# A change to a kernel

A Trainium2 kernel in raw Bass. Each change is traced through the code before it is run; then its result is given, and at the end why.

## The inputs

From the reference program:

~~~python
kernel_name = 'mk_gps_d1_gnn_r64_7f28a4'
~~~

The reference program's inputs, by name, type and shape:

~~~text
x: float32 [10000, 512]
src: int32 [12500]
dst: int32 [12500]
L0_gnn_W1: float32 [512, 1024]
L0_gnn_a_src1: float32 [4, 256]
L0_gnn_a_dst1: float32 [4, 256]
L0_gnn_b1: float32 [1024]
L0_gnn_W2: float32 [1024, 1024]
L0_gnn_a_src2: float32 [4, 256]
L0_gnn_a_dst2: float32 [4, 256]
L0_gnn_b2: float32 [1024]
L0_gnn_Wfc: float32 [1024, 512]
L0_gnn_bfc: float32 [512]
L0_mix_qkv_w: float32 [1536, 512]
L0_mix_qkv_b: float32 [1536]
L0_mix_out_w: float32 [512, 512]
L0_mix_out_b: float32 [512]
L0_mix_ln_gamma: float32 [512]
L0_mix_ln_beta: float32 [512]
L0_ffn_Wr: float32 [512, 8]
L0_ffn_br: float32 [8]
L0_ffn_W1: float32 [8, 512, 32]
L0_ffn_b1: float32 [8, 32]
L0_ffn_W2: float32 [8, 32, 512]
L0_ffn_b2: float32 [8, 512]
~~~

## The kernel

This version passes the check below. Parts that the changes do not touch are left out, as marked.

~~~python
import concourse.bass as bass
from concourse import mybir
from contextlib import ExitStack
f32 = mybir.dt.float32
f32r = mybir.dt.float32r
bf16 = mybir.dt.bfloat16
i32 = mybir.dt.int32
ALU = mybir.AluOpType
ACT = mybir.ActivationFunctionType
AX = mybir.AxisListType
P = 128
N = 10000
D = 512
HC = 1024
HEADS = 4
C = HC // HEADS
NT = -(-N // P)
LAST = N - (NT - 1) * P
NPAD = NT * P
HALF = 2 * C + 2 * HEADS
ALS, ALD = 2 * C, 2 * C + HEADS
ALS2, DEN = HALF + 2 * C, HALF + 2 * C + HEADS
ROW = 2 * HALF
# ... lines 24 to 26 left out
EP, EK = 125, 100
SLOTS = 64
NITEMS = -(-(NT + (EP * EK) // SLOTS + 4) // 4) * 4
IG = NITEMS // 4
PADSLOT = 16384 * 256 + 255
NEG = -1.0e30
# ... lines 33 to 39 left out
assert NITEMS % 4 == 0 and IG <= P
def head_at(h):
    return h * C if h < 2 else HALF + (h - 2) * C
def chunk_at(k):
    return k * P if k < 4 else HALF + (k - 4) * P
# ... lines 45 to 51 left out
    def mark(self, ins):
        ins.then_inc(self.sem, 1)
        self.n += 1
    def sync(self):
        self.eng.wait_ge(self.sem, self.base + self.n)
    def link(self, ins):
        self.mark(ins)
        self.sync()
def semaphores(nc, stack, suffix=""):
# ... lines 61 to 64 left out
    def sem(name):
        taken.append(nc.alloc_semaphore(name + suffix))
# ... lines 67 to 69 left out
def wait_apart(e, sem, value, carrier):
    e.wait_ge(sem, value)
    e.sem_inc(carrier, 1)
def build(nc, x, src, dst, W1, as1, ad1, b1, W2, as2, ad2, b2, Wfc, bfc, qkv_w, qkv_b, out_w, out_b,
# ... lines 74 to 77 left out
    slots = nc.dram_tensor("slot_table", (NITEMS * SLOTS, 1), i32)
    keep = ExitStack()
    with keep:
        def ksb(name, shape, dt=f32):
            return keep.enter_context(nc.sbuf_tensor(name, shape, dt))
        K = {}
        K["ident"] = ksb("ident", [P, P])
# ... lines 85 to 88 left out
        K["items"] = ksb("items", [1, 2 * NITEMS], i32)
        K["nitems"] = ksb("nitems", [1, 2], i32)
        K["iota"] = ksb("iota_node", [P, P])
        K["slot_src"] = ksb("slot_src", [2 * SLOTS, NITEMS], i32)
        K["slot_dst"] = ksb("slot_dst", [2 * SLOTS, NITEMS])
# ... lines 94 to 110 left out
def edges(nc, K, pre, src, dst, dram):
    with ExitStack() as st:
        def sb(name, shape, dt=f32):
            return st.enter_context(nc.sbuf_tensor(name, shape, dt))
# ... lines 115 to 122 left out
        iop = K["iota"]
        oh = sb("edge_in_tile", [EP, NT, EK], bf16)
        ol = sb("loop_in_tile", [EP, NT, EK], bf16)
        on = sb("at_node", [EP, EK, P], bf16)
        rk = sb("rank", [P, NT, EK])
        low = sb("earlier", [P, P], bf16)
        one = sb("ones_b", [P, P], bf16)
# ... lines 130 to 137 left out
        row = sb("item_row", [1, NITEMS])
        first = sb("item_first", [1, NITEMS])
        par = sb("item_parity", [1, NITEMS])
        offl = sb("item_base", [1, NITEMS])
        nn = sb("n_items_f", [1, 2])
        ni = sb("n_items_i", [1, 2], i32)
        pad = sb("pad_slots", [P, NITEMS * SLOTS // P], i32)
        zr = sb("zero_row", [P, NT])
        psa = [st.enter_context(nc.psum_tensor(f"ps_rank{i}", [P, 5 * EK], f32)) for i in range(2)]
        psb = [st.enter_context(nc.psum_tensor(f"ps_total{i}", [P, 5 * EK], f32)) for i in range(2)]
        psl = st.enter_context(nc.psum_tensor("ps_loops", [P, NT], f32))
        psi = st.enter_context(nc.psum_tensor("ps_items", [1, NITEMS], f32))
# ... lines 150 to 156 left out
        def _(e):
# ... lines 158 to 160 left out
            for h in range(2):
                e.dma_start(pre["w1"][:, :, h * HALF:h * HALF + 2 * C],
                            pre["src"]["w1"][:, h * 2 * C:(h + 1) * 2 * C].rearrange("(k p) n -> p k n", p=P)).then_inc(pre["loaded"], 16)
            for j, a in enumerate(pre["src"]["att"]):
                e.dma_start(pre["att"][:, j, :], a.rearrange("(o h) c -> o (h c)", o=1).to_broadcast([P, HC])).then_inc(pre["loaded"], 16)
# ... lines 166 to 170 left out
        def _(e):
            pc = Chain(e, pool)
            e.memset(pad[:, :], PADSLOT).then_inc(pads, 1)
            pc.mark(e.memset(K["ident"][:, :], 0.0))
# ... lines 175 to 179 left out
            pc.mark(e.affine_select(out=K["ident"][:, :], in_=K["ident"][:, :], compare_op=ALU.not_equal,
# ... lines 181 to 188 left out
            pc.mark(e.iota(iot[:, :], pattern=[[1, NT]], base=0, channel_multiplier=0,
                           allow_small_or_imprecise_dtypes=True))
            pc.mark(e.iota(iop[:, :], pattern=[[1, P]], base=0, channel_multiplier=0,
                           allow_small_or_imprecise_dtypes=True))
            pc.mark(e.iota(itp[:, :], pattern=[[IG, 4]], base=0, channel_multiplier=1,
                           allow_small_or_imprecise_dtypes=True))
            pc.mark(e.iota(par[:, :].rearrange("p (a b) -> p a b", b=2), pattern=[[0, NITEMS // 2], [1, 2]],
# ... lines 196 to 199 left out
        def _(e):
# ... lines 201 to 206 left out
            c.mark(e.tensor_tensor(ed[:, :], se[:, :], de[:, :], ALU.not_equal))
# ... lines 208 to 218 left out
            e.tensor_tensor(oh[:, :, :], iot[0:EP, :].unsqueeze(2).to_broadcast([EP, NT, EK]),
                            te[:, :].unsqueeze(1).to_broadcast([EP, NT, EK]), ALU.is_equal).then_inc(onehots, 1)
            e.tensor_tensor(ol[:, :, :], iot[0:EP, :].unsqueeze(2).to_broadcast([EP, NT, EK]),
                            tl[:, :].unsqueeze(1).to_broadcast([EP, NT, EK]), ALU.is_equal).then_inc(onehots, 1)
            e.tensor_tensor(on[:, :, :], iop[0:EP, :].unsqueeze(1).to_broadcast([EP, EK, P]),
                            lf[:, :].unsqueeze(2).to_broadcast([EP, EK, P]), ALU.is_equal).then_inc(onehots, 1)
            for j, (a, b) in enumerate(chunks):
                w = (b - a) * EK
                e.wait_ge(mm_done, j + 1)
                c.link(e.tensor_tensor_scan(rk[:, a:b, :].rearrange("p a b -> p (a b)"),
                                            wrap[:, 0:b - a, :].rearrange("p a b -> p (a b)"),
                                            psb[j % 2][:, 0:w], 0.0, ALU.mult, ALU.add))
# ... lines 231 to 235 left out
            c.link(e.tensor_scalar(cnt[:, :], cnt[:, :], float(SLOTS - 1), None, ALU.add))
# ... lines 237 to 242 left out
            c.link(e.tensor_scalar(base[:, :], base[:, :], float(SLOTS), None, ALU.mult))
            c.link(e.tensor_tensor(rk[0:EP, :, :], rk[0:EP, :, :],
                                   base[0:EP, :].unsqueeze(2).to_broadcast([EP, NT, EK]), ALU.add))
            c.link(e.tensor_tensor(rk[0:EP, :, :], rk[0:EP, :, :], oh[:, :, :], ALU.mult))
            c.link(e.tensor_reduce(pf[:, :], rk[0:EP, :, :].rearrange("p t k -> p k t"), axis=AX.X, op=ALU.add))
# ... lines 248 to 250 left out
            for g in range(4):
                c.link(e.tensor_scalar(cmp_[:, :], end[:, :], itp[:, g:g + 1], None, ALU.is_le))
                c.link(e.reduce_sum(tlt[:, g:g + 1], cmp_[:, :], axis=AX.X))
# ... lines 254 to 256 left out
            c.mark(e.tensor_copy(K["items"][:, 0:NITEMS], row[:, :]))
            c.link(e.memset(first[:, :], 1.0))
            c.link(e.tensor_tensor(first[:, 1:NITEMS], row[:, 1:NITEMS], row[:, 0:NITEMS - 1], ALU.not_equal))
# ... lines 260 to 263 left out
            c.link(e.tensor_copy(K["items"][:, NITEMS:2 * NITEMS], offl[:, :]))
# ... lines 265 to 270 left out
        def _(e):
            e.wait_ge(consts, 1)
            e.wait_ge(onehots, 1)
            for j, (a, b) in enumerate(chunks):
# ... lines 275 to 278 left out
                e.matmul(psb[j % 2][:, 0:w], one[0:EP, :], m, start=True, stop=True)
# ... lines 280 to 285 left out
            for g in range(4):
                last = e.matmul(psi[:, g * IG:(g + 1) * IG], tlt[0:IG, g:g + 1], K["ident"][0:IG, 0:IG],
                                start=True, stop=True)
            last.then_inc(items_row, 1)
def dense_in(nc, K, pre, wq, x, qkv_b, gamma, beta, dram):
    with ExitStack() as st:
        def sb(name, shape, dt=f32):
            return st.enter_context(nc.sbuf_tensor(name, shape, dt))
# ... lines 294 to 299 left out
def weights_in(nc, K, pre, st, w1, wkv, bkv, wq, qkv_b, gamma, beta):
    def sb(name, shape, dt=f32):
        return st.enter_context(nc.sbuf_tensor(name, shape, dt))
# ... lines 303 to 310 left out
    psb = [st.enter_context(nc.psum_tensor(f"ps_wb{i}", [P, D], f32)) for i in range(2)]
# ... lines 312 to 320 left out
    def _(e):
        for t, s in ((gc, gamma), (bc, beta), (qb, qkv_b[0:D])):
            e.dma_start(t[:, :], s.rearrange("(k p) -> p k", p=P), allow_slow_non_contiguous=True).then_inc(small_in, 16)
        e.dma_start(kvb[:, :], qkv_b[D:3 * D].rearrange("(o c) -> o c", o=1).to_broadcast([P, 2 * D])).then_inc(small_in, 16)
# ... lines 325 to 343 left out
    def _(e):
        for n, (b, k) in enumerate(BLOCKS):
            if n >= 2:
                e.wait_ge(taken, n - 1)
            for j in range(4):
                last = e.transpose(pst[n % 2][:, j * P:(j + 1) * P], qs[:, 4 * b + j, k * P:(k + 1) * P], K["ident"][:, :])
# ... lines 350 to 352 left out
        for b in range(2):
            for k in range(KD):
                e.matmul(psb[b][:, :], brep[:, k, :], raw[:, k, (b + 1) * D:(b + 2) * D], start=(k == 0), stop=(k == KD - 1))
# ... lines 356 to 360 left out
    def _(e):
        c = Chain(e, dv)
        for k in range(KD):
            c.link(e.tensor_tensor(paired(tmp[:, 1, k % 2, :]), halves(w1s[:, k, :]), paired(arep[:, 1, :]), ALU.mult))
            c.mark(e.reduce_sum(w1s[:, k, ALD:HALF], tmp[:, 1, k % 2, :].rearrange("p (h c) -> p h c", h=HEADS), axis=AX.X))
            e.wait_ge(pool_prod, k + 1)
            e.reduce_sum(w1s[:, k, ALS:ALD], tmp[:, 0, k % 2, :].rearrange("p (h c) -> p h c", h=HEADS), axis=AX.X).then_inc(folded, 1)
# ... lines 368 to 372 left out
        c.link(e.tensor_copy(w1s[:, :, ALS2:DEN], w1s[:, :, ALS:ALD]))
        for lo, hi in ((ALS, HALF), (ALS2, DEN)):
            c.mark(e.tensor_copy(w1[:, 0, :, lo:hi], w1s[:, :, lo:hi]))
        c.sync()
        for lo, hi in ((ALS, HALF), (ALS2, DEN)):
            c.mark(e.tensor_tensor(w1[:, 1, :, lo:hi], w1s[:, :, lo:hi], w1[:, 0, :, lo:hi].bitcast(f32), ALU.subtract))
        e.wait_ge(small_in, 64)
        e.tensor_copy(brep[:, :, :], bc[:, :].unsqueeze(2).to_broadcast([P, KD, P])).then_inc(rep_ready, 1)
# ... lines 381 to 385 left out
        for b in range(2):
            c.mark(e.tensor_tensor(bkv[:, b * D:(b + 1) * D], kvb[:, b * D:(b + 1) * D], psb[b][:, :], ALU.add))
        c.link(e.tensor_tensor(K["bq"][:, :], qb[:, :], psq[:, :], ALU.add))
def tiles_in(nc, K, st, w1, wkv, bkv, x, dram):
    def sb(name, shape, dt=f32):
        return st.enter_context(nc.sbuf_tensor(name, shape, dt))
# ... lines 392 to 410 left out
    names = ("var_ready roots_ready scales_ready xn_ready x_turned hi_ready lo_ready h_done h_taken den_ready "
             "k_done v_done k_taken v_taken kexp_ready kv_ready kvt_done kvt_taken x_free ho_free "
             "a_dve bn_seen slot_free slot_copied").split()
    S = {n: sem(n) for n in names}
# ... lines 415 to 419 left out
    def _(e):
        with e.Fori(0, TRIPS) as t:
            it = e.snap(t)
            for p in range(2):
                i = it * 2 + p
                e.wait_ge(S["xn_ready"], i + 1)
                e.dma_start(xb[:, p, :], x[bass.ds(i * P, P), :]).then_inc(x_in[p], 16)
# ... lines 427 to 430 left out
    def _(e):
        with e.Fori(0, EK // 2) as t:
            it = e.snap(t)
            for p in range(2):
                k = it * 2 + p
                e.tensor_copy(idx[:, p, 0:1], K["pos"][0:EP, bass.ds(k, 1)]).then_inc(S["slot_copied"], 1)
                e.tensor_copy(idx[:, p, 1:2], K["val"][0:EP, bass.ds(k, 1)]).then_inc(S["slot_copied"], 1)
                wait_apart(e, S["slot_copied"], k * 2 + 2, S["slot_free"])
                e.indirect_dma_start(out=dram["slots"].ap(), out_offset=bass.IndirectOffsetOnAxis(ap=idx[:, p, 0:1], axis=0),
                                     in_=idx[:, p, 1:2], in_offset=None, bounds_check=NITEMS * SLOTS - 1,
# ... lines 441 to 443 left out
    def _(e):
# ... lines 445 to 449 left out
        def normalise(i, p):
# ... lines 451 to 454 left out
            e.activation(xn[:, :], xb[:, p, :], ACT.Identity, bias=K["stat"][:, bass.ds(i, 1), 1],
                         scale=K["stat"][:, bass.ds(i, 1), 0]).then_inc(S["xn_ready"], 1)
# ... lines 457 to 460 left out
        def body(i, it, p, ahead=True):
# ... lines 462 to 465 left out
            q = K["stat"][:, bass.ds(i, 1), 2]
# ... lines 467 to 475 left out
            e.wait_ge(S["den_ready"], i + 1)
            e.dma_start(dram["h1t"].ap()[bass.ds(i * P, P), :], ho[:, p, :]).then_inc(h_out[p], 16)
# ... lines 478 to 487 left out
    def _(e):
        c = Chain(e, S["a_dve"])
        def stats(i, it, p):
# ... lines 491 to 499 left out
            s = K["stat"][:, bass.ds(i, 1), :]
            c.mark(e.tensor_copy(K["stat"][:, bass.ds(i, 1), 2], sq[:, 1:2]))
            c.link(e.reciprocal(K["stat"][:, bass.ds(i, 1), 0], sq[:, 0:1]))
            e.scalar_tensor_tensor(K["stat"][:, bass.ds(i, 1), 1], mv[:, 0:1], -1.0, K["stat"][:, bass.ds(i, 1), 0],
# ... lines 504 to 507 left out
        def body(i, it, p, ahead=True):
# ... lines 509 to 511 left out
            e.tensor_copy(ho[:, p, DEN:ROW], K["den0"][:, bass.ds(i, 1)].to_broadcast([P, HEADS])).then_inc(S["den_ready"], 1)
# ... lines 513 to 554 left out
    def _(e):
# ... lines 556 to 558 left out
        def turn(i):
            e.wait_ge(S["xn_ready"], i + 3)
            e.wait_ge(S["lo_ready"], i + 1)
            for k in range(KD):
                last = e.transpose(pst[:, k * P:(k + 1) * P], xn[:, k * P:(k + 1) * P], K["ident"][:, :])
# ... lines 564 to 606 left out
def gat_weights(nc, K, st, layer, w, bcol, bias, W, att_s, att_d, dram):
    def sb(name, shape, dt=f32):
        return st.enter_context(nc.sbuf_tensor(f"{name}{layer}", shape, dt))
# ... lines 610 to 614 left out
    raw = sb("slots_raw", [IG, 4, SLOTS], i32)
    si, di = sb("slots_src_i", [IG, 4, SLOTS], i32), sb("slots_dst_i", [IG, 4, SLOTS], i32)
    sf = sb("slots_f", [IG, 2, 4, 2, SLOTS])
    ps = [st.enter_context(nc.psum_tensor(f"ps_slots{layer}{i}", [2 * SLOTS, NITEMS], f32)) for i in range(2)]
# ... lines 619 to 628 left out
    def _(e):
        if layer == 1:
            e.dma_start(raw[:, :, :], dram["slots"].ap().rearrange("(g i s) o -> i g (s o)", i=IG, s=SLOTS)).then_inc(s_in, 16)
            for j, a in enumerate((att_s, att_d)):
                e.dma_start(arep[:, j, :], a.rearrange("(o h) c -> o (h c)", o=1).to_broadcast([P, HC])).then_inc(a_in, 16)
# ... lines 634 to 639 left out
        for k in range(KH):
            e.wait_ge(w_in[k], 16)
            e.activation(product_part(w[:, 0, k, :]), product_part(ws[:, k, :]), ACT.Copy).then_inc(w_hi, 1)
    def low(e, k):
        return e.tensor_tensor(product_part(w[:, 1, k, :]), product_part(ws[:, k, :]), product_part(w[:, 0, k, :]).bitcast(f32),
                               ALU.subtract)
    @block.gpsimd
    def _(e):
        if layer == 1:
            e.wait_ge(a_in, 32)
        for k in range(KH):
            if layer == 1:
                e.wait_ge(w_in[k], 16)
                if k >= 2:
                    e.wait_ge(folded, k - 1)
                e.tensor_tensor(paired(tmp[:, 0, k % 2, :]), halves(ws[:, k, :]), paired(arep[:, 0, :]), ALU.mult).then_inc(pool_prod, 1)
            if k % 2 == 0:
                e.wait_ge(w_hi, k + 1)
                low(e, k).then_inc(pool_lo, 1)
        e.wait_ge(pool_lo, KH // 2)
    @block.vector
    def _(e):
        c = Chain(e, dv)
        if layer == 1:
            e.wait_ge(s_in, 16)
            c.mark(e.tensor_scalar(si[:, :, :], raw[:, :, :], 8, None, ALU.arith_shift_right))
            c.mark(e.tensor_scalar(di[:, :, :], raw[:, :, :], 255, None, ALU.bitwise_and))
            c.sync()
            for h in range(2):
                c.mark(e.tensor_scalar(sf[:, 0, :, h, :], si[:, :, :], 2.0, float(h), ALU.mult, ALU.add))
                c.mark(e.tensor_copy(sf[:, 1, :, h, :], di[:, :, :]))
            c.sync()
            e.engine_nop().then_inc(parts, 1)
            e.wait_ge(turned, 1)
            c.mark(e.tensor_copy(K["slot_src"][:, :], ps[0][:, :]))
            c.mark(e.tensor_copy(K["slot_dst"][:, :], ps[1][:, :]))
            e.wait_ge(a_in, 32)
        for k in range(KH):
            if layer == 1:
                e.wait_ge(w_in[k], 16)
                c.link(e.tensor_tensor(paired(tmp[:, 1, k % 2, :]), halves(ws[:, k, :]), paired(arep[:, 1, :]), ALU.mult))
                c.mark(e.reduce_sum(ws[:, k, ALD:HALF], tmp[:, 1, k % 2, :].rearrange("p (h c) -> p h c", h=HEADS), axis=AX.X))
                e.wait_ge(pool_prod, k + 1)
                e.reduce_sum(ws[:, k, ALS:ALD], tmp[:, 0, k % 2, :].rearrange("p (h c) -> p h c", h=HEADS), axis=AX.X)\
                 .then_inc(folded, 1)
            if k % 2:
                e.wait_ge(w_hi, k + 1)
                c.mark(low(e, k))
        if layer == 1:
            e.wait_ge(folded, KH)
            c.sync()
            c.link(e.tensor_copy(ws[:, :, ALS2:DEN], ws[:, :, ALS:ALD]))
            for lo, hi in ((ALS, HALF), (ALS2, DEN)):
                c.mark(e.tensor_copy(w[:, 0, :, lo:hi], ws[:, :, lo:hi]))
            c.sync()
            for lo, hi in ((ALS, HALF), (ALS2, DEN)):
                c.mark(e.tensor_tensor(w[:, 1, :, lo:hi], ws[:, :, lo:hi], w[:, 0, :, lo:hi].bitcast(f32), ALU.subtract))
        c.sync()
    @block.tensor
    def _(e):
        if layer == 1:
            e.wait_ge(parts, 1)
            for j in range(2):
                for g in range(4):
                    last = e.matmul(ps[j][:, g * IG:(g + 1) * IG], sf[:, j, g, :, :].rearrange("i h s -> i (h s)"),
                                    K["ident"][0:IG, 0:IG], start=True, stop=True)
            last.then_inc(turned, 1)
def gat_items(nc, K, st, layer, w, bcol, table, result):
    def sb(name, shape, dt=f32):
        return st.enter_context(nc.sbuf_tensor(f"{name}{layer}", shape, dt))
    sem = semaphores(nc, st, str(layer))
    def ps(name, rows=P):
        return st.enter_context(nc.psum_tensor(f"{name}{layer}", [rows, D], f32))
    first = layer == 1
    OW = ROW if first else D
    SH = HEADS * SLOTS
    state = sb("state", [P, 4, ROW])
    flat = state[:, :, :].rearrange("p a b -> p (a b)")
# ... lines 718 to 729 stand in the diff
    ee = sb("exponents", [P, SH + HEADS])
    ex = sb("weights", [P, SH + HEADS])
    dn = sb("den_part", [P, 3, HEADS])
    cs = sb("base_scale", [P, HEADS])
    pr = sb("alpha", [P, 2, 2, SLOTS])
    pt = sb("alpha_t", [P, 2 * P])
    ff = sb("features_t", [P, 2, D])
    ft = sb("features_t_parts", [P, 2, 2, HC], f32r)
# ... lines 738 to 744 stand in the diff
    tab, res = table.ap(), result.ap()
    half_rows = tab.rearrange("n (a b) -> (n a) b", a=2)
    block = st.enter_context(nc.Block())
    def pairs(e):
        return e.value_load(K["nitems"][0:1, 0:1], min_val=1, max_val=NITEMS // 2 - 2)
    def base_of(e, i):
        return e.value_load(K["items"][0:1, bass.ds(i + NITEMS, 1)], min_val=0, max_val=3 * ROW)
    def tile_of(e, i):
        return e.value_load(K["items"][0:1, bass.ds(i, 1)], min_val=0, max_val=NT - 1)
    @block.sync
    def _(e):
        for p in range(2):
            e.sem_inc(h_out[p], 16)
        def load(i, p):
            t = tile_of(e, i)
            e.dma_start(state[:, p, :], tab[bass.ds(t * P, P), :]).then_inc(loaded[p], 16)
        load(0, 0)
        load(1, 1)
        e.wait_ge(S["combined"], 2)
        load(2, 0)
        n = pairs(e)
        with e.Fori(0, n) as tt:
            it = e.snap(tt)
            for p in range(2):
                i = e.snap(it * 2 + p)
                e.wait_ge(S["combined"], i + 3)
                load(i + 3, 1 - p)
                t = tile_of(e, i)
                if first:
                    e.wait_ge(S["h2_taken"], i + 2)
                    e.wait_ge(S["den_ready"], i + 2)
                else:
                    e.wait_ge(S["h0_taken"], i + 3)
                e.sem_inc(S["ended"], 1)
                wait_apart(e, h_out[1 - p], it * 16 + (16, 32)[p], S["ended"])
                e.dma_start(res[bass.ds(t * P, P), :], ho[:, p, :]).then_inc(h_out[p], 16)
        for p in range(2):
            wait_apart(e, h_out[p], n * 16 + 16, S["ended"])
            wait_apart(e, loaded[p], n * 16 + (32, 16)[p], S["ended"])
    @block.gpsimd
    def _(e):
        e.sem_inc(S["second_ready"], 1)
        def index(i, p):
            e.tensor_copy(ix[:, p:p + 1], K["slot_src"][:, bass.ds(i, 1)]).then_inc(S["index_ready"], 1)
        def gather(i, p):
            wait_apart(e, S["index_ready"], i + 1, S["pool_apart"])
# ... lines 791 to 796 stand in the diff
        e.memset(gr[:, :, :], 0.0)
        index(0, 0)
# ... lines 799 to 804 stand in the diff
        n = pairs(e)
        with e.Fori(0, n) as tt:
            it = e.snap(tt)
            for p in range(2):
                i = e.snap(it * 2 + p)
                second_low(i, p)
# ... lines 811 to 816 stand in the diff
    def _(e):
        e.sem_inc(S["pt_ready"], 1)
        e.sem_inc(S["f_ready"], 1)
        e.sem_inc(S["h0_taken"], 1 if first else 2)
        e.sem_inc(S["h1_taken"], 1)
        e.sem_inc(S["h2_taken"], 1)
        def exps(i):
            e.wait_ge(S["e_ready"], i + 1)
            e.activation(ex[:, :], ee[:, :], ACT.Exp).then_inc(S["x_ready"], 1)
        def alphas(i):
            e.wait_ge(S["b_done"], i + 2)
            e.activation(pt[:, :], psp[:, 0:2 * P], ACT.Copy).then_inc(S["pt_ready"], 1)
        def features(i, j):
            n = i * 2 + j
            e.wait_ge(S["turned"], n + 1)
            e.wait_ge(S[("first_ready", "second_ready")[j]], i + 1)
            for b in range(4):
                last = e.activation(ff[:, j, b * P:(b + 1) * P], pst[:, b * P:(b + 1) * P], ACT.Relu,
                                    bias=bcol[:, 4 * j + b:4 * j + b + 1])
            last.then_inc(S["f_ready"], 1)
        def high(i, p, j):
            e.wait_ge(S["f_ready"], i * 2 + j + 2)
            e.wait_ge(last_done, i + 1)
            e.activation(ft[:, p, 0, j * D:(j + 1) * D], ff[:, j, :], ACT.Copy).then_inc(S[("first_hi", "second_hi")[j]], 1)
        exps(0)
        alphas(0)
        exps(1)
        features(0, 0)
        high(0, 0, 0)
        features(0, 1)
        n = pairs(e)
        with e.Fori(0, n) as tt:
            it = e.snap(tt)
            for p in range(2):
                i = e.snap(it * 2 + p)
                alphas(i + 1)
                high(i, p, 1)
                exps(i + 2)
                if first:
                    e.wait_ge(S["h0_done"], i + 1)
                    e.wait_ge(h_out[p], it * 16 + 16)
                    e.activation(ho[:, p, 0:CUT], psh0[:, 0:CUT], ACT.Copy).then_inc(S["h0_taken"], 1)
                features(i + 1, 0)
                high(i + 1, 1 - p, 0)
                features(i + 1, 1)
                if first:
                    e.wait_ge(S["h1_done"], i + 1)
                    e.activation(ho[:, p, CUT:2 * CUT], psh1[:, 0:CUT], ACT.Copy).then_inc(S["h1_taken"], 1)
                    e.wait_ge(S["h2_done"], i + 3)
                    e.activation(ho[:, p, 2 * CUT:WEXT], psh2[:, 0:WEXT - 2 * CUT], ACT.Copy).then_inc(S["h2_taken"], 1)
                else:
                    e.wait_ge(S["h0_done"], i + 3)
                    e.wait_ge(h_out[p], it * 16 + 16)
                    e.activation(ho[:, p, :], (psh0, psh1)[p][:, :], ACT.Copy).then_inc(S["h0_taken"], 1)
    @block.vector
    def _(e):
        c = Chain(e, S["b_dve"])
        e.sem_inc(S["s_taken"], 1)
# ... lines 875 to 881 stand in the diff
        c.sync()
        before = c.n
        def prepare(i, it, p):
            e.wait_ge(gathered[p], it * 16 + 16)
            e.wait_ge(S["a_done"], i + 1)
            als = gr[:, p, ALS:ALD]
            c.mark(e.tensor_copy(yh[:, :], als))
# ... lines 889 to 895 stand in the diff
            e.tensor_tensor(ft[:, p, 1, 0:D], ff[:, 0, :], ft[:, p, 0, 0:D].bitcast(f32), ALU.subtract).then_inc(S["first_ready"], 1)
# ... lines 897 to 914 stand in the diff
            e.tensor_tensor(ee[:, 0:SH].rearrange("p (h s) -> p h s", h=HEADS), s[:, :, :],
                            z2[:, 0:HEADS].unsqueeze(2).to_broadcast([P, HEADS, SLOTS]), ALU.subtract).then_inc(S["e_ready"], 1)
        def softmax_weights(i, p, o):
            new = state[:, 2 + p, :]
            bd = flat[:, bass.ds(o + DEN, HEADS)]
            e.wait_ge(S["x_ready"], i + 1)
            xe = ex[:, 0:SH].rearrange("p (h s) -> p h s", h=HEADS)
            c.mark(e.tensor_tensor(dn[:, 1, :], ex[:, SH:SH + HEADS], bd, ALU.mult))
            c.link(e.reduce_sum(dn[:, 0, :], xe, axis=AX.X))
            c.link(e.tensor_tensor(new[:, DEN:ROW], dn[:, 0, :], dn[:, 1, :], ALU.add))
            c.link(e.reciprocal(dn[:, 2, :], new[:, DEN:ROW]))
            e.wait_ge(S["combined"], i + 1)
            e.wait_ge(S["b_done"], i + 1)
            c.mark(e.tensor_tensor(cs[:, :], dn[:, 1, :], dn[:, 2, :], ALU.mult))
            e.tensor_tensor(pr[:, :, :, :].rearrange("p a g s -> p g a s"), xe.rearrange("p (g a) s -> p g a s", g=2),
                            dn[:, 2, :].rearrange("p (g a) -> p g a", g=2).unsqueeze(3).to_broadcast([P, 2, 2, SLOTS]), ALU.mult)\
             .then_inc(S["p_ready"], 1)
        def combine(i, p, o):
            e.wait_ge(S["c_done"], i + 1)
            e.wait_ge(S["p_ready"], i + 1)
            e.wait_ge(S["combined"], i + 1)
            for h in range(HEADS):
                a = (psa0, psa1)[h // 2][:, (h % 2) * C:(h % 2 + 1) * C]
                last = e.scalar_tensor_tensor(state[:, 2 + p, head_at(h):head_at(h) + C], flat[:, bass.ds(o + head_at(h), C)],
                                              cs[:, h:h + 1], a, ALU.mult, ALU.add)
            last.then_inc(S["combined"], 1)
        prepare(0, 0, 0)
        base = [base_of(e, i) for i in range(2)]
        softmax_exponents(0, 0, 0, base[0])
        softmax_weights(0, 0, base[0])
        prepare(1, 0, 1)
        softmax_exponents(1, 0, 1, base[1])
        combine(0, 0, base[0])
        softmax_weights(1, 1, base[1])
        start = c.n - before
        n = pairs(e)
        with e.Fori(0, n) as tt:
            it = e.snap(tt)
            c.base, c.n = e.snap(it * start + (start + before)), 0
            for p in range(2):
                i = e.snap(it * 2 + p)
                prepare(i + 2, it + 1, p)
                base = [base[1] if p else base_of(e, i + 1), base_of(e, i + 2)]
                first_low(i, p)
                softmax_exponents(i + 2, it + 1, p, base[1])
                combine(i + 1, 1 - p, base[0])
                softmax_weights(i + 2, p, base[1])
                if first:
                    t = tile_of(e, i)
                    e.wait_ge(h_out[p], it * 16 + 16)
                    e.tensor_copy(ho[:, p, DEN:ROW], K["den0"][:, bass.ds(t, 1)].to_broadcast([P, HEADS])).then_inc(S["den_ready"], 1)
            assert c.n == start, (c.n, start)
    @block.tensor
    def _(e):
        e.sem_inc(S["a_done"], 1)
        e.sem_inc(S["b_done"], 1)
        e.sem_inc(last_done, 2)
# ... lines 972 to 978 stand in the diff
            wait_apart(e, S["pt_ready"], i + 1, S["pe_apart"])
            for j in range(2):
                last = e.transpose(psp[:, j * P:(j + 1) * P], pr[:, j, :, :].rearrange("p g s -> p (g s)"), K["ident"][:, :])
            last.then_inc(S["b_done"], 1)
        def aggregate(i, p):
            e.wait_ge(S["pt_ready"], i + 2)
            e.wait_ge(S["combined"], i + 1)
            for j in range(2):
                for g in range(2):
                    rows, cols = slice(g * SLOTS, (g + 1) * SLOTS), slice(j * C, (j + 1) * C)
                    last = e.matmul((psa0, psa1)[g][:, cols], pt[rows, j * P:(j + 1) * P], gr[rows, p, cols], start=True, stop=True)
            last.then_inc(S["c_done"], 1)
        def turn(i, p, j):
            e.wait_ge(S["combined"], i + 2)
            e.wait_ge(S["f_ready"], i * 2 + j + 1)
            for b in range(4):
                k = 4 * j + b
                last = e.transpose(pst[:, b * P:(b + 1) * P], state[:, 2 + p, chunk_at(k):chunk_at(k) + P], K["ident"][:, :])
            last.then_inc(S["turned"], 1)
        def product(out, p, ks, c0, c1):
            for k in ks:
                for n, (a, b) in enumerate(((0, 0), (0, 1), (1, 0))):
# ... lines 1001 to 1006 stand in the diff
        aggregate(0, 0)
        turn(0, 0, 0)
        turn(0, 0, 1)
        n = pairs(e)
        with e.Fori(0, n) as tt:
            it = e.snap(tt)
            for p in range(2):
                i = e.snap(it * 2 + p)
                h0 = psh0 if first or p == 0 else psh1
                turn_alpha(i + 1)
                spread(i + 2)
                e.wait_ge(S["first_ready"], i + 2)
                e.wait_ge(S["h0_taken"], i + 1)
                c0, c1 = BANKS[0] if first else (0, D)
                out = h0[:, 0:c1 - c0]
                early = (0, 1, 2) if first else (0, 1)
                product(out, p, early, c0, c1)
                aggregate(i + 1, 1 - p)
                product(out, p, [k for k in range(4) if k not in early], c0, c1)
                e.wait_ge(S["second_ready"], i + 2)
                if first:
                    product(out, p, (4, 5, 6, 7), c0, c1).then_inc(S["h0_done"], 1)
                    e.wait_ge(S["h1_taken"], i + 1)
                    c0, c1 = BANKS[1]
                    product(psh1[:, 0:c1 - c0], p, (0,), c0, c1)
                    turn(i + 1, 1 - p, 0)
                    product(psh1[:, 0:c1 - c0], p, (1, 2, 3, 4, 5, 6, 7), c0, c1).then_inc(S["h1_done"], 1)
                    e.wait_ge(S["h2_taken"], i + 1)
                    c0, c1 = BANKS[2]
                    product(psh2[:, 0:c1 - c0], p, (0,), c0, c1)
                    turn(i + 1, 1 - p, 1)
                    product(psh2[:, 0:c1 - c0], p, (1, 2, 3, 4, 5, 6, 7), c0, c1).then_inc(S["h2_done"], 1)
                else:
                    product(h0[:, :], p, (4,), 0, D)
                    turn(i + 1, 1 - p, 0)
                    product(h0[:, :], p, (5, 6), 0, D)
                    turn(i + 1, 1 - p, 1)
                    product(h0[:, :], p, (7,), 0, D).then_inc(S["h0_done"], 1)
def tail(nc, K, wq, x, bfc, out_w, out_b, Wr, br, fW1, fb1, fW2, fb2, out, dram):
    with ExitStack() as st:
        def sb(name, shape, dt=f32):
            return st.enter_context(nc.sbuf_tensor(name, shape, dt))
        T = dict(mw=sb("mix_out_w", [P, 2, KD, D], f32r), w1=sb("expert_w1", [P, 2, KD, 2 * P], f32r),
                 w2=sb("expert_w2", [P, 2, 2, D], f32r), wr=sb("router_w", [P, 2, KD, NE], f32r),
                 b2=sb("expert_b2", [NE, 2, D], f32r), ks=sb("ksum_by_head", [P, KD, NE]), bias=sb("bias_rep", [P, D]),
                 br=sb("router_b_rep", [P, GT, NE]), b1=sb("expert_b1_c", [P, 2]), sel=sb("expert_rows", [NE, 2 * P], f32r), head=sb("head_rows", [NE, D], f32r),
                 tri=sb("earlier_b", [P, P], bf16), one=sb("ones_bf", [P, P], bf16), i8=sb("iota_8", [P, NE]))
        with ExitStack() as prep:
            tail_weights(nc, K, prep, T, bfc, out_w, out_b, Wr, br, fW1, fb1, fW2, fb2)
        tail_groups(nc, K, st, T, wq, x, out, dram)
def tail_weights(nc, K, st, T, bfc, out_w, out_b, Wr, br, fW1, fb1, fW2, fb2):
    def sb(name, shape, dt=f32):
        return st.enter_context(nc.sbuf_tensor(name, shape, dt))
    sem = semaphores(nc, st)
    ow = sb("out_w_rows", [P, KD, D])
    owt = sb("out_w_t", [P, KD, D])
    w1s, w2s, wrs, b2s = sb("ew1_stage", [P, KD, 2 * P]), sb("ew2_stage", [P, 2, D]), sb("wr_stage", [P, KD, NE]), sb("eb2_stage", [NE, D])
    ob = sb("out_b_rep", [P, D])
    brs = sb("br_stage", [P, NE])
    bm = sb("head_mask", [P, P])
    sels = sb("rows_stage", [NE, 2 * P + D])
    kvm = sb("kv_masked", [P, KD, P])
    kvt = sb("kv_turned", [P, KD, P])
    pst = [st.enter_context(nc.psum_tensor(f"ps_owt{i}", [P, D], f32)) for i in range(2)]
    psm = [st.enter_context(nc.psum_tensor(f"ps_mw{i}", [P, D], f32)) for i in range(2)]
    ow_in, rest_in, act_in, mask, turned, taken, kv_masked, products, p_taken, dv, pool = (sem(n) for n in (
        "ow_loaded", "tail_loaded", "tail_small_loaded", "mask_ready", "ow_turned", "ow_taken", "kv_masked_ready", "mix_products",
        "mix_taken", "tail_dve", "tail_pool"))
    block = st.enter_context(nc.Block())
    @block.sync
    def _(e):
        e.dma_start(ow[:, :, :], out_w.rearrange("(b p) c -> p b c", p=P)).then_inc(ow_in, 16)
        for k in range(KD):
            e.dma_start(w1s[:, k, :].rearrange("p (e f) -> p e f", e=NE),
                        fW1[:, k * P:(k + 1) * P, :].rearrange("e p f -> p e f")).then_inc(rest_in, 16)
        e.dma_start(w2s[:, :, :], fW2.rearrange("e f d -> (e f) d").rearrange("(k p) d -> p k d", p=P)).then_inc(rest_in, 16)
        e.dma_start(wrs[:, :, :], Wr.rearrange("(k p) e -> p k e", p=P)).then_inc(rest_in, 16)
# ... lines 1084 to 1086 left out
    def _(e):
        e.dma_start(T["bias"][:, :], bfc.rearrange("(o c) -> o c", o=1).to_broadcast([P, D])).then_inc(act_in, 16)
        e.dma_start(ob[:, :], out_b.rearrange("(o c) -> o c", o=1).to_broadcast([P, D])).then_inc(act_in, 16)
        e.dma_start(brs[:, :], br.rearrange("(o c) -> o c", o=1).to_broadcast([P, NE])).then_inc(act_in, 16)
# ... lines 1091 to 1099 left out
    def _(e):
# ... lines 1101 to 1104 left out
        c.mark(e.iota(T["i8"][:, :], pattern=[[1, NE]], base=0, channel_multiplier=0, allow_small_or_imprecise_dtypes=True))
# ... lines 1106 to 1114 left out
        e.engine_nop().then_inc(mask, 1)
    @block.tensor
    def _(e):
        e.wait_ge(ow_in, 16)
        for k in range(KD):
            if k >= 2:
                e.wait_ge(taken, k - 1)
            for j in range(4):
                last = e.transpose(pst[k % 2][:, j * P:(j + 1) * P], ow[:, j, k * P:(k + 1) * P], K["ident"][:, :])
# ... lines 1124 to 1126 left out
        for k in range(KD):
            last = e.transpose(pst[0][:, k * P:(k + 1) * P], kvm[:, k, :], K["ident"][:, :])
# ... lines 1129 to 1135 left out
    def _(e):
        c = Chain(e, dv)
        e.wait_ge(mask, 1)
# ... lines 1139 to 1143 left out
        e.tensor_tensor(kvm[:, :, :], K["kv"][:, :, 0:P], bm[:, :].unsqueeze(1).to_broadcast([P, KD, P]), ALU.mult)\
# ... lines 1145 to 1156 left out
        c.mark(e.tensor_copy(T["br"][:, :, :], brs[:, :].unsqueeze(1).to_broadcast([P, GT, NE])))
# ... lines 1158 to 1162 left out
def tail_groups(nc, K, st, T, wq, x, out, dram):
    def sb(name, shape, dt=f32):
        return st.enter_context(nc.sbuf_tensor(name, shape, dt))
# ... lines 1166 to 1186 left out
    run = sb("r_running", [P, NE])
# ... lines 1188 to 1193 left out
    names = ("xn_ready dve_apart chain_b xt_hi xt_lo t_turned sum_a sum_b sum_ready q_done q_taken qrelu_ready q_ready m_done m_taken rs_ready "
             "n_done qn_ready qp_hi qp_lo o_done z_ready var_ready sd_ready zs_ready zn_ready zn_ready_pool z_turned zt_hi zt_lo "
             "rt_done lt_ready r_done lg_ready re_ready sel_ready c_done c_taken gate_ready gt_done gs_hi gs_lo h_done h_taken g_done "
             "hg_ready hs_hi hs_lo w_done out_ready tail_chain pe_apart_t pool_apart_t r_taken").split()
    S = {n: sem("t_" + n) for n in names}
# ... lines 1199 to 1213 left out
        before = u < 0
# ... lines 1215 to 1217 left out
    REST = NT - FULL * GT
# ... lines 1219 to 1228 left out
    def _(e):
        HALF = REST - 1
        def tiles(a, g, j0, j1):
            return a[bass.ds(g * GN + j0 * P, (j1 - j0) * P), :].rearrange("(j p) d -> p j d", p=P)
        y = dram["yt"].ap()
        def load(g):
            e.wait_ge(S["sum_ready"], g * GT + GT)
            e.dma_start(xb[:, 0:HALF, :], tiles(x, g, 0, HALF)).then_inc(x_in, 16)
            if isinstance(g, int) and g == FULL:
                e.dma_start(xb[0:LAST, HALF, :], x[(NT - 1) * P:N, :]).then_inc(x_in2, 16)
                e.dma_start(yb[:, 0:REST, :], tiles(y, g, 0, REST)).then_inc(y_in, 16)
            else:
                e.dma_start(xb[:, HALF:GT, :], tiles(x, g, HALF, GT)).then_inc(x_in2, 16)
# ... lines 1242 to 1249 left out
    def _(e):
# ... lines 1251 to 1254 left out
        def body(r, a, b, ahead):
# ... lines 1256 to 1270 left out
            if b:
# ... lines 1272 to 1276 left out
                if not (isinstance(g, int) and g == NG - 1):
                    e.dma_start(out[bass.ds(g * GN, GN), :].rearrange("(j p) d -> p j d", p=P), ob[:, :, :]).then_inc(stored, 16)
# ... lines 1279 to 1285 left out
    def _(e):
# ... lines 1287 to 1298 left out
        def normed(g, n_x):
            e.wait_ge(x_in, n_x)
            e.wait_ge(x_in2, n_x)
            for j in range(GT):
                e.wait_ge(S["sum_ready"], g * GT + GT)
                s = K["stat"]
                e.activation(xn[:, j, :], xb[:, j, :], ACT.Identity, bias=s[:, bass.ds(g * GT + j, 1), 1],
                             scale=s[:, bass.ds(g * GT + j, 1), 0]).then_inc(S["xn_ready"], 1)
# ... lines 1307 to 1366 left out
    def _(e):
# ... lines 1368 to 1382 left out
        def body(r, a, b, ahead):
# ... lines 1384 to 1390 left out
            if a:
                for j in range(GT):
# ... lines 1393 to 1397 left out
                    e.scalar_tensor_tensor(t1[:, j, :], xn[:, j, :], s[:, bass.ds(r * GT + j, 1), 2], xb[:, j, :], ALU.mult, ALU.add)\
# ... lines 1399 to 1471 left out
        wide = lambda i: t4[:, i, :].unsqueeze(2).to_broadcast([P, GT, NE])
        def choose(g):
# ... lines 1474 to 1477 left out
            cb.link(e.tensor_reduce(v(0), lg[:, :, :], axis=AX.X, op=ALU.max))
            e.tensor_tensor(lg[:, :, :], lg[:, :, :], wide(0), ALU.subtract).then_inc(S["lg_ready"], 1)
            e.wait_ge(S["re_ready"], g + 1)
            cb.link(e.reduce_sum(v(1), pe[:, :, :], axis=AX.X))
# ... lines 1482 to 1494 left out
            it8 = T["i8"][:, :].unsqueeze(1).to_broadcast([P, GT, NE])
            cb.mark(e.tensor_tensor(s0[:, :, :], it8, i8f[:, :, 0:1].to_broadcast([P, GT, NE]), ALU.is_equal))
            cb.mark(e.tensor_tensor(s1[:, :, :], it8, i8f[:, :, 1:2].to_broadcast([P, GT, NE]), ALU.is_equal))
# ... lines 1498 to 1502 left out
        def gates(g):
            e.wait_ge(S["c_done"], g + 1)
            e.wait_ge(S["c_taken"], g + 1)
            cb.link(e.tensor_tensor(po[:, :, :], psc[:, 0:GT * NE].rearrange("p (j e) -> p j e", j=GT),
                                   run[:, :].unsqueeze(1).to_broadcast([P, GT, NE]), ALU.add))
            e.tensor_tensor(run[:, :], run[:, :], psc[:, GT * NE:(GT + 1) * NE], ALU.add).then_inc(S["c_taken"], 1)
            cb.link(e.tensor_scalar(po[:, :, :], po[:, :, :], float(CAP), None, ALU.is_lt))
            cb.link(e.tensor_tensor(tw[:, :, :], tw[:, :, :], po[:, :, :], ALU.mult))
            cb.link(e.reduce_sum(v(3), tw[:, :, :], axis=AX.X))
# ... lines 1512 to 1518 left out
    def _(e):
        PARTS = ((0, 0), (0, 1), (1, 0))
        def turn_x(g, tiles):
            for j in tiles:
# ... lines 1523 to 1529 left out
                for k in range(KD):
                    last = e.transpose(pst[j % 2][:, k * P:(k + 1) * P], xn[:, j, k * P:(k + 1) * P], K["ident"][:, :])
                last.then_inc(S["t_turned"], 1)
        def turn_z(g, tiles):
            for j in tiles:
# ... lines 1535 to 1544 left out
                for k in range(KD):
                    last = e.transpose(pst[j % 2][:, k * P:(k + 1) * P], xn3[:, j, k * P:(k + 1) * P], K["ident"][:, :])
# ... lines 1547 to 1567 left out
        def body(r, a, b, ahead):
# ... lines 1569 to 1586 left out
            if b:
# ... lines 1588 to 1596 left out
                for j in range(GT):
                    last = e.transpose(pss[:, j * NE:(j + 1) * NE], lt[:, j * P:(j + 1) * P], K["ident"][0:NE, 0:NE])
# ... lines 1599 to 1620 left out
            if b:
                e.wait_ge(S["gate_ready"], g + 1)
                e.wait_ge(S["r_taken"], g + 2)
                for j in range(GT):
                    last = e.transpose(pss[0:NE, j * P:(j + 1) * P], ga[:, j, :], K["ident"][:, :])
# ... lines 1626 to 1677 left out
~~~

## The check

Each version is built for the chip and then run in the instruction-level simulator with its race detector on. The run must end, and the outputs must be finite and agree with the reference within bounds. A version can fail by a data race, a semaphore race, a deadlock, NaN or inf, wrong values, a read of memory that it has not written, or a refusal by the build. The simulator fills memory that was never written with NaN and refuses most reads of bytes that still belong to an earlier tile.

## Change 1, to the kernel above

~~~diff
--- before.py
+++ after.py
@@ -718,12 +718,13 @@
     gr = sb("edge_rows", [P, 2, HALF])
     ix = sb("edge_index", [P, 2], i32)
     dm = sb("edge_node", [P, P], f32r)
-    y = sb("edge_logit_diag", [P, 5, SLOTS], f32r)
+    y = sb("edge_logit_diag", [P, HEADS, SLOTS], f32r)
+    not_at = sb("edge_not_node", [P, P], f32r)
+    absent = sb("minus_diag", [P, HEADS, SLOTS], f32r)
     twin = sb("ident_twice", [P, SLOTS])
     below = sb("minus_below", [P, 1])
     yh = sb("edge_logit_high", [P, HEADS], f32r)
     yw = sb("edge_logit_parts", [P, HEADS])
-    pen = sb("mask", [P, SLOTS])
     s = sb("logits", [P, HEADS, SLOTS])
     mx = sb("edge_max", [P, HEADS])
     z2 = sb("new_old_max", [P, 2 * HEADS])
@@ -738,7 +739,7 @@
     ho = sb("next_rows", [P, 2, OW])
     psb, psp, psa0, psa1, pst, psh0, psh1, psh2 = (ps(n) for n in ("ps_b", "ps_p", "ps_a0", "ps_a1", "ps_t", "ps_h0", "ps_h1", "ps_h2"))
     names = ("d_ready a_done s_taken e_ready x_ready p_ready b_done pt_ready c_done combined turned f_ready first_hi second_hi "
-             "first_ready second_ready h0_done h1_done h2_done h0_taken h1_taken h2_taken den_ready index_ready b_dve ended pool_apart pe_apart").split()
+             "first_ready second_ready h0_done h1_done h2_done h0_taken h1_taken h2_taken den_ready index_ready n_ready neg_ready b_dve ended pool_apart pe_apart").split()
     S = {n: sem(n) for n in names}
     last_done = S["h2_done" if first else "h0_done"]
     gathered, loaded, h_out = ([sem(f"{n}{p}_") for p in range(2)] for n in ("gathered", "loaded", "rows_out"))
@@ -791,6 +792,9 @@
             e.indirect_dma_start(out=gr[:, p, :], out_offset=None, in_=half_rows,
                                  in_offset=bass.IndirectOffsetOnAxis(ap=ix[:, p:p + 1], axis=0),
                                  bounds_check=2 * N - 1, oob_is_err=False).then_inc(gathered[p], 16)
+        def others(i):
+            wait_apart(e, S["a_done"], i + 1, S["pool_apart"])
+            e.tensor_scalar(not_at[:, :], K["iota"][:, :], K["slot_dst"][:, bass.ds(i, 1)], None, ALU.not_equal).then_inc(S["n_ready"], 1)
         def second_low(i, p):
             wait_apart(e, S["second_hi"], i + 1, S["pool_apart"])
             e.tensor_tensor(ft[:, p, 1, D:HC], ff[:, 1, :], ft[:, p, 0, D:HC].bitcast(f32), ALU.subtract).then_inc(S["second_ready"], 1)
@@ -799,6 +803,9 @@
         index(1, 1)
         gather(0, 0)
         gather(1, 1)
+        others(0)
+        others(1)
+        others(2)
         e.wait_ge(S["c_done"], 1)
         index(2, 0)
         gather(2, 0)
@@ -811,6 +818,7 @@
                 wait_apart(e, S["c_done"], i + 2, S["pool_apart"])
                 index(i + 3, 1 - p)
                 gather(i + 3, 1 - p)
+                others(i + 3)
         for p in range(2):
             wait_apart(e, gathered[p], n * 16 + (32, 16)[p], S["pool_apart"])
     @block.scalar
@@ -875,7 +883,8 @@
         e.sem_inc(S["combined"], 1)
         e.sem_inc(S["first_ready"], 1)
         e.sem_inc(S["den_ready"], 1)
-        c.mark(e.tensor_copy(y[:, 4, :], K["ident"][:, 0:SLOTS]))
+        e.tensor_scalar(absent[:, :, :], K["ident"][:, 0:SLOTS].unsqueeze(1).to_broadcast([P, HEADS, SLOTS]), NEG, None, ALU.mult)\
+         .then_inc(S["neg_ready"], 1)
         c.mark(e.tensor_tensor(twin[:, :], K["ident"][:, 0:SLOTS], K["ident"][:, SLOTS:P], ALU.add))
         c.mark(e.memset(below[0:SLOTS, :], 0.0))
         c.mark(e.memset(below[SLOTS:P, :], -1.0))
@@ -889,7 +898,7 @@
             e.tensor_scalar(dm[:, :], K["iota"][:, :], K["slot_dst"][:, bass.ds(i, 1)], None, ALU.is_equal)
             c.sync()
             c.link(e.scalar_tensor_tensor(yw[:, :], yh[:, :].bitcast(f32), below[:, 0:1], als, ALU.mult, ALU.add))
-            e.tensor_tensor(y[:, 0:HEADS, :], twin[:, :].unsqueeze(1).to_broadcast([P, HEADS, SLOTS]),
+            e.tensor_tensor(y[:, :, :], twin[:, :].unsqueeze(1).to_broadcast([P, HEADS, SLOTS]),
                             yw[:, :].unsqueeze(2).to_broadcast([P, HEADS, SLOTS]), ALU.mult).then_inc(S["d_ready"], 1)
         def first_low(i, p):
             e.wait_ge(S["first_hi"], i + 1)
@@ -897,18 +906,17 @@
         def softmax_exponents(i, it, p, o):
             new = state[:, 2 + p, :]
             e.wait_ge(S["a_done"], i + 2)
-            c.link(e.tensor_scalar(pen[:, :], psb[:, SH:SH + SLOTS], -1.0, -NEG, ALU.add, ALU.mult))
-            e.tensor_tensor(s[:, :, :], psb[:, 0:SH].rearrange("p (h s) -> p h s", h=HEADS),
-                            pen[:, :].unsqueeze(1).to_broadcast([P, HEADS, SLOTS]), ALU.add).then_inc(S["s_taken"], 1)
-            e.wait_ge(S["s_taken"], i + 2)
-            c.link(e.tensor_reduce(mx[:, :], s[:, :, :], axis=AX.X, op=ALU.max))
+            spread = psb[:, 0:SH].rearrange("p (h s) -> p h s", h=HEADS)
+            c.link(e.tensor_reduce(mx[:, :], spread, axis=AX.X, op=ALU.max))
             e.wait_ge(loaded[p], it * 16 + 16)
             bm, ba = (flat[:, bass.ds(o + k, HEADS)] for k in (ALS, ALD))
             c.mark(e.tensor_copy(new[:, ALD:HALF], ba))
             c.link(e.tensor_tensor(new[:, ALS:ALD], mx[:, :], bm, ALU.max))
             c.mark(e.tensor_tensor(z2[:, HEADS:2 * HEADS], bm, new[:, ALD:HALF], ALU.add))
             c.mark(e.tensor_tensor(z2[:, 0:HEADS], new[:, ALS:ALD], new[:, ALD:HALF], ALU.add))
-            c.link(e.tensor_tensor(s[:, :, :], s[:, :, :], new[:, ALD:HALF].unsqueeze(2).to_broadcast([P, HEADS, SLOTS]), ALU.add))
+            e.tensor_tensor(s[:, :, :], spread, new[:, ALD:HALF].unsqueeze(2).to_broadcast([P, HEADS, SLOTS]), ALU.add).then_inc(S["s_taken"], 1)
+            e.wait_ge(S["s_taken"], i + 2)
+            c.sync()
             c.mark(e.scalar_tensor_tensor(z2[:, :], z2[:, :], 0.2, z2[:, :], ALU.mult, ALU.max))
             c.link(e.scalar_tensor_tensor(s[:, :, :], s[:, :, :], 0.2, s[:, :, :], ALU.mult, ALU.max))
             e.tensor_tensor(ee[:, SH:SH + HEADS], z2[:, HEADS:2 * HEADS], z2[:, 0:HEADS], ALU.subtract)
@@ -972,7 +980,9 @@
         def spread(i):
             e.wait_ge(S["d_ready"], i + 1)
             e.wait_ge(S["s_taken"], i + 1)
-            e.matmul(psb[:, 0:SH + SLOTS], dm[:, :], y[:, :, :].rearrange("p a b -> p (a b)"), start=True, stop=True)\
+            e.matmul(psb[:, 0:SH], dm[:, :], y[:, :, :].rearrange("p a b -> p (a b)"), start=True, stop=False)
+            e.wait_ge(S["n_ready"], i + 1)
+            e.matmul(psb[:, 0:SH], not_at[:, :], absent[:, :, :].rearrange("p a b -> p (a b)"), start=False, stop=True)\
              .then_inc(S["a_done"], 1)
         def turn_alpha(i):
             e.wait_ge(S["p_ready"], i + 1)
@@ -1001,6 +1011,7 @@
                     last = e.matmul(out, ft[:, p, a, k * P:(k + 1) * P], w[:, b, k, c0:c1],
                                     start=(k == 0 and n == 0), stop=(k == KH - 1 and n == 2))
             return last
+        e.wait_ge(S["neg_ready"], 1)
         spread(0)
         turn_alpha(0)
         spread(1)
~~~

### Trace

**Step 1. Hunks in order.**
- Buffers: `y` shrinks from 5 to `HEADS` = 4 blocks of 64. `not_at` [P,P] f32r and `absent` [P,4,64] f32r are added, and `pen` is removed.
- Semaphores: `n_ready` and `neg_ready` are added.
- Pool gains `others(i)`, called for 0, 1, 2 in the prologue and for i+3 at each trip's end.
- Vector setup: `absent` replaces the `y[:, 4, :]` copy.
- `prepare` writes all of `y`.
- `softmax_exponents` reads `psb` directly in two instructions, and `s_taken` moves to the second.
- `spread` becomes two matmuls accumulating in `psb[:, 0:256]`, with a wait on `n_ready` between them.
- Tensor waits on `neg_ready` once before `spread(0)`.

**Step 2. Is the arithmetic the same?**
Slot s occupies partitions s and 64+s, since `sf[:, 0, :, h, :]` carries `2*src + h` and the dst part is copied to both h. The first matmul gives psb[node, h, s] = high + low of `als` when slot s is at the node, and 0 otherwise. `absent[row, h, s]` is `ident[row, s]*NEG`, nonzero only at row = s < 64. The second matmul therefore adds `NEG` once when `slot_dst[s] != node`, and 0 * -1e30 = -0 otherwise. Rows 64 to 127 of `ident[:, 0:64]` are zero, so nothing is doubled. Present slots keep their logit and the others get about -1e30. The old form was psb + (mask-1)*1e30, the same value up to the rounding of `NEG` in f32r.

**Step 3. Could that rounding matter?**
It would only if the running maximum were itself -1e30. The maximum is `max(mx, bm)`, where `bm` comes from the ALS columns of the loaded row, which are logits from the product, or, when an item continues the same tile, of the previous item's row in `state`, which hold its running maximum. A masked slot becomes max(-2e29, -1e30) = -2e29, and after the subtraction exp gives 0. Pad slots have dst 255, never equal to 0..127, so every node sees `NEG` for them. Their gather is skipped and `gr` holds the memset 0 or an older finite row. No inf or NaN arises.

**Step 4. Accumulation bits.**
The first matmul has `start=True, stop=False` and the second `start=False, stop=True`, on the same 256 columns and the same 128 partitions. The Trainium skill's PSUM page says the first clears the bank's bits, overwrites and sets them, and the second then adds. Nothing else writes `ps_b` between them, because the only instruction there is a wait. The output is 256 fp32 = 1 KiB, within one bank.

**Step 5. `not_at` under both engines.**
`a_done` starts at 1 through `e.sem_inc(S["a_done"], 1)`. `spread(k)` takes it to k+2.
- `others(0)` waits for 1 and passes; n_ready becomes 1.
- `others(1)` waits for 2, that is `spread(0)` done.
- `others(2)` waits for 3, that is `spread(1)` done.
- Middle trip i=5: `others(8)` waits for 9, reached by `spread(7)`, which the tensor issues in trip 5.

Each overwrite follows the last read. Each read in `spread(i)` follows `n_ready >= i+1`, and the (i+1)-th increment is exactly `others(i)`. No later increment can stand in, since `others(i+1)` needs `spread(i)` finished. `n_ready` has one incrementing engine.

**Step 6. Can the new pool wait close a cycle?**
In the prologue, `others(2)` stands before `index(2, 0)`. It needs `spread(1)`: d_ready 2 from `prepare(1)`, s_taken 2 from exponents(0), and n_ready 2. `prepare(1)` needs `gathered[1]` at 16, from `gather(1, 1)`, already issued, and a_done 2. `turn_alpha(0)` before it needs weights(0), fed by `exps(0)`. None of these needs index(2).

In trip i, pool runs `second_low(i)`, waits c_done i+2, gathers i+3, then waits a_done i+4. `spread(i+2)` precedes `aggregate(i+1)` on the tensor queue, so a_done i+4 is already implied. `spread(i+2)` needs n_ready i+3, from `others(i+2)` in the previous trip or the prologue. At the last trip i = 2n-1, the column is 2n+2; n ≤ NITEMS/2-2 gives at most NITEMS-2, in bounds. There is no cycle here.

**Step 7. `s_taken` now falls after the `loaded[p]` wait. Does that block the tensor?**
`spread(i+2)` needs exponents(i+1), which needs load(i+1). Just before it, `turn_alpha(i+1)` waits `p_ready`, from weights(i+1), which runs after all of exponents(i+1). That dependency therefore existed already. For `spread(1)`, load(0,0) is unconditional and `turn_alpha(0)` already covers it. load(2,0) waits combined 2 from `combine(0)`, which comes in the vector prologue before exponents(2). The move adds no new edge.

**Step 8. `psb` between vector and tensor.**
Vector waits `a_done >= i+2`. The increment sits on the second matmul, and the TensorE page says matmuls complete in program order, so the first is covered too. The reduce is linked, and the add increments `s_taken` to i+2. `spread(i+1)` waits for i+2, so both reads are over before the bank is rewritten. Each vector instruction has only one PSUM tensor input; the other operand, `new[:, ALD:HALF]`, is SBUF.

**Step 9. Same-engine reads on vector.**
`new[:, ALD:HALF]` is marked and the following `c.link` waits for it before z2 and the add read it. Both z2 writes are marked. The removed link after them is replaced by `c.sync()` before z2 is read. `s` is covered by `e.wait_ge(S["s_taken"], i + 2)`: 1 initial plus i+1 adds. The `s` write against earlier reads comes after the linked reduce, so the vector queue has waited past them.

**Step 10. Chain counts.**
The setup drops one mark, and `before = c.n` is taken afterwards. Exponents now has two fewer links. The prologue makes two prepares, two exponents and two weights, exactly as one loop trip does, so `assert c.n == start` holds. `combine` and `first_low` add nothing to the chain.

**Step 11. `absent`, `y`, `dm`.**
`absent` is written once, its increment takes neg_ready to 1, and tensor waits before `spread(0)`. `y` and `dm` are overwritten in `prepare(i)` after a_done i+1, hence after both matmuls of `spread(i-1)`. No reader of `y[:, 4]` or `pen` remains.

**Step 12. Legality and space.**
`others` uses SBUF only; its [P,1] scalar is fp32 and starts at partition 0, like the iota. Both operands of the new matmul are f32r. Growth is 512 + 1024 - 256 - 256 = 1024 bytes per partition, and the full total cannot be formed from the printed lines. Three semaphores at most per layer are a small addition against the 256 on the core, of which some are reserved.

That semaphore figure needs correcting: there are two new names, not three.

**Step 13. End of the block.**
The last `others(2n+2)` has no waiter. The `gathered` waits behind it do not show that it finished. Safety relies on the closing of `nc.Block()`, whose code is not printed. The last `softmax_weights` likewise leaves `pr` unawaited on vector. This remains a small risk and not a shown fault.

**Step 14. Weighing.**
The riskiest new access is pool's overwrite of `not_at` while the tensor may still read it. `wait_apart(e, S["a_done"], i + 1, S["pool_apart"])` closes it, and `e.wait_ge(S["n_ready"], i + 1)` closes the other direction. No failure was found in the printed lines. What remains is the block's end, the acceptance of `not_equal` with an f32r output on pool, and space. The forecast is a pass.

Verdict before the run: it passes the check (chance of passing: 84 in 100).

### Result

The version was refused by the build.

~~~text
AssertionError: tensor_scalar on nc.gpsimd: op0=not_equal and op1=bypass must each be one of bypass, add, subtract, mult, max, min, is_equal, is_gt, is_ge, is_le, is_lt, the Pool engine's TENSOR_SCALAR op set (neuron-cc: NCC_IXCG966 "Instruction engine check failed (Pool)"; a bit-vector op pair is a Vector-engine-only form there, NCC_IBIR766). not_equal and the bit-vector ops run on nc.vector.tensor_scalar; divide, pow, mod and abs_max on neither engine's tensor_scalar
  line 606, in gat: gat_items(nc, K, st, layer, w, bcol, table, result)
  line 785, in gat_items: @block.gpsimd
  line 806, in _: others(0)
  line 797, in others: e.tensor_scalar(not_at[:, :], K["iota"][:, :], K["slot_dst"][:, bass.ds(i, 1)], None, ALU.not_equal).then_inc(S["n_ready"], 1)
~~~

## Trying a fix

The message refuses `tensor_scalar` on `nc.gpsimd` because `op0=not_equal` is outside the Pool engine's set; `op1=bypass` is inside it. The rejected call is the one change 1 added in `others`, reached at build time through `others(0)`. Step 14 left this acceptance open without settling it. With `absent` kept as it is, the repair has to give 1 where `iota` differs from `slot_dst` and 0 elsewhere; here it uses two permitted operations. `is_equal` against the slot's node gives 1 or 0, and a second `is_equal` against 0.0 inverts that exactly. This keeps the work, the semaphores and the sign of `absent` as they are; moving it to the vector engine would alter its queue. The other printed `not_equal` lines are `affine_select` and `tensor_tensor`, which the passing kernel already had.

~~~diff
--- before.py
+++ after.py
@@ -795,5 +795,5 @@
         def others(i):
             wait_apart(e, S["a_done"], i + 1, S["pool_apart"])
-            e.tensor_scalar(not_at[:, :], K["iota"][:, :], K["slot_dst"][:, bass.ds(i, 1)], None, ALU.not_equal).then_inc(S["n_ready"], 1)
+            e.tensor_scalar(not_at[:, :], K["iota"][:, :], K["slot_dst"][:, bass.ds(i, 1)], 0.0, ALU.is_equal, ALU.is_equal).then_inc(S["n_ready"], 1)
         def second_low(i, p):
             wait_apart(e, S["second_hi"], i + 1, S["pool_apart"])
~~~

Both operations are now named in the message's permitted set, and the 0 or 1 result is exact in f32r, so the second matmul gets the mask the change intended. No semaphore, count or buffer moves. The new risk is a pointer scalar beside an immediate in one Pool instruction. The refusal came before the rest was checked, so the unawaited last `others` could still show. A pass is likely. Chance of passing: 83 in 100.

The patched version passed the check.

The pass bears out the pair of comparisons, the fp32 pointer scalar beside the immediate 0.0, and the added buffers; the patched version was not run on a chip. The patch cures the fault for the check: Pool now has an accepted instruction that gives the mask the change wanted. It gives up nothing of the change and adds no wait. `ALU.subtract` of 1.0 after `is_equal`, with `absent` scaled by `-NEG`, would be another mend.

## Why change 1 failed

Each engine's `tensor_scalar` has its own op set, and the build checks it when it meets the instruction, so no schedule or data matters; the rule comes from the message. Before the change Vector made the mask: `dm` with `ALU.is_equal`, then `pen` by add and multiply on `psb`. Pool had no inequality to compute in these lines.

On a chip. The build refuses this version, so no program exists and nothing reaches a chip.

The trace in hindsight. Step 12 fell short on legality. What it says of `others`, "uses SBUF only" and a [P,1] scalar starting at partition 0, is true, but it never took up the op. Step 14 did name "the acceptance of `not_equal` with an f32r output on pool" as open, then forecast a pass. The printed code gave reason to doubt: its `not_equal` comparisons, such as `e.tensor_tensor(ed[:, :], se[:, :], de[:, :], ALU.not_equal)`, are `tensor_tensor` calls marked on the chain `c`, likely on the vector engine, and the `compare_op` of `affine_select` on Pool belongs to another instruction. No printed Pool `tensor_scalar` of the passing kernel uses it. Pool's op set itself stands in the message, not in the kernel's printed lines.

Step 10 holds: the `pen` link and the link on the `s` add are gone, the link on the max remains, and prologue and trip stay equal. Step 13 left the end of the block open as a small risk, and step 14 left space open; the patched version keeps the unawaited last `others` and the added buffers, and it passed the check.

To carry over. When a change places a `tensor_scalar` on `gpsimd`, check `op0` and `op1` each against Pool's own set: `not_equal` is refused there, while `is_equal`, `is_lt`, `is_le`, `is_gt` and `is_ge` are accepted, as the message states.
